# Transformer layer: differential causal attention, routed feed-forward, second causal attention

A Trainium2 kernel in raw Bass, and a series of changes to it. Each change is traced through the code, then its result is given.

The kernel keeps all tokens of `x_all` in SBUF and runs the phases A1, A2, A3, F, B and F in turn, each with its own instruction streams per engine. A1 normalises the tokens, projects them and splits queries and keys into three bf16 parts; A2 runs 16 jobs (eight groups of four heads, two batches). In A2 the PE makes scores for a masked row maximum, VectorE reduces them to `negm`, GpSimd splits `negm` into rows that are added to `rq`, and the PE then makes transposed scores that ScalarE exponentiates into the three slots of `ex`. `values` sums those against `v1`, whose column `A_V` is one, so the denominator comes with the numerator. Semaphores wrapped in `Count` order the engines; `ps` gives three banks to scores, one to the sums and two pairs to the items that feed VectorE.

## The inputs

The reference program's inputs, by name, type and shape:

~~~text
L0_attn_a_x: float32 [2, 1024, 128]
L0_attn_a_w_attn: float32 [128, 384]
L0_attn_a_w_proj: float32 [128, 128]
L0_attn_a_lambda_q1: float32 [4]
L0_attn_a_lambda_q2: float32 [4]
L0_attn_a_lambda_k1: float32 [4]
L0_attn_a_lambda_k2: float32 [4]
L0_attn_a_gamma: float32 [8]
L0_attn_b_Wq: float32 [128, 1024]
L0_attn_b_bq: float32 [1024]
L0_attn_b_Wk: float32 [128, 1024]
L0_attn_b_bk: float32 [1024]
L0_attn_b_Wv: float32 [128, 1024]
L0_attn_b_bv: float32 [1024]
L0_attn_b_Wo: float32 [1024, 128]
L0_attn_b_bo: float32 [128]
L0_ffn_W: float32 [128, 128]
L0_ffn_Wp: float32 [32, 128]
L0_ffn_bp: float32 [32]
L0_ffn_sim: float32 [32, 4]
L0_ffn_temp: float32 [1]
L0_ffn_Wd0: float32 [1, 128]
L0_ffn_Wu0: float32 [128, 1]
L0_ffn_Wd1: float32 [2, 128]
L0_ffn_Wu1: float32 [128, 2]
L0_ffn_Wd2: float32 [4, 128]
L0_ffn_Wu2: float32 [128, 4]
L0_ffn_Wd3: float32 [8, 128]
L0_ffn_Wu3: float32 [128, 8]
~~~

## The kernel

This version passes the check below. Parts that the changes do not touch are left out, as marked.

~~~python
from contextlib import ExitStack
import concourse.bass as bass
from concourse import mybir
F32 = mybir.dt.float32
BF16 = mybir.dt.bfloat16
ALU = mybir.AluOpType
ACT = mybir.ActivationFunctionType
X = mybir.AxisListType.X
P = 128
D = 128
BATCH = 2
T = 1024
NT = T // P
TILES = BATCH * NT
EPS = 1e-5
NEG = -1e30
BIG = 3e38
LAMBDA_INIT = 0.2
A_HD = 4
A_V = 8
GROUPS = 8
TERM_Q = (0, 0, 1, 0, 1, 2)
TERM_K = (0, 1, 0, 2, 1, 0)
M_ROW = len(TERM_Q) * A_HD
H = 16
C = 64
HID = H * C
QKV = 4 * HID
PROJ = 32
E = 4
R_PAD = 8
CLAMP_MAX = 4.605170185988092
FT = 4
class Count:
    def __init__(self, sem, per, first=0):
        self.sem, self.per, self.first, self.n = sem, per, first, 0
    def at(self, it, k):
        return it * self.per + (self.first + k)
    def next(self, it):
        self.n += 1
        return self.at(it, self.n)
    def check(self):
        assert self.n == self.per, (self.sem, self.n, self.per)
def phase_a1(nc, a, loads, x_all, k, t32, rows_q, rows_k, rq, rk, v1, sq):
    S = TILES // FT
    with ExitStack() as ctx:
        sb = lambda n, s, d=F32: ctx.enter_context(nc.sbuf_tensor("a1_" + n, s, d))
        sem = lambda n, per=0: Count(ctx.enter_context(nc.semaphore("a1_" + n)), per)
# ... lines 49 to 52 left out
        ps_t = ctx.enter_context(nc.psum_tensor("a1_ps_t", [P, 2, FT * P], F32))
        ps_qk = ctx.enter_context(nc.psum_tensor("a1_ps_qk", [P, 2, 2, FT * P], F32))
        ps_v = ctx.enter_context(nc.psum_tensor("a1_ps_v", [P, FT * P], F32))
        ps_n = ctx.enter_context(nc.psum_tensor("a1_ps_n", [PROJ, E], F32))
# ... lines 57 to 78 left out
        @block.sync
        def _(sp):
            sp.dma_start(x_all[:], a["x"]).then_inc(x_loaded.sem, 16)
            for name in rest[0::2]:
                sp.dma_start(k[name][:], a[name]).then_inc(loaded.sem, 16)
            sp.wait_ge(loaded.sem, 16 * len(rest))
        def parts(eng_ns, eng, step, rows, i, s):
            left = qk[:, i, cols(s)]
            for part in range(3):
                dst = rows[:, part, cols(s)]
                eng_ns.tensor_copy(dst, left).then_inc(step.sem, 1)
                eng.wait_ge(step.sem, step.next(0))
                if part < 2:
                    eng_ns.tensor_tensor(left, left, dst, ALU.subtract).then_inc(step.sem, 1)
                    eng.wait_ge(step.sem, step.next(0))
        @block.vector
        def _(dve):
            nc.vector.memset(k["ones3"][:], 1.0)
            nc.vector.memset(rq[:], 0.0)
            dve.wait_ge(x_loaded.sem, 16)
            layernorm_statistics(nc, dve, stat_step, x_all[:], xn, sq, st, 0)
            dve.wait_ge(rstd_ready.sem, 1)
            for s in range(S):
                nc.vector.tensor_tensor(xn[:, piece(s)], xn[:, piece(s)],
                                        st[:, 3, piece(s)].unsqueeze(2).broadcast_to([P, FT, D]), ALU.mult).then_inc(xn_ready.sem, 1)
            dve.wait_ge(loaded.sem, 16 * len(rest))
            lams = k["lams"]
            nc.vector.tensor_tensor(k["tmp"][:, 0:2, :], lams[:, 0:4:2, :], lams[:, 1:4:2, :], ALU.mult).then_inc(const_step.sem, 1)
# ... lines 107 to 113 left out
            for s in range(S):
                dve.wait_ge(qkv_taken.sem, 3 * s + 1)
                parts(nc.vector, dve, q_step, rows_q, 0, s)
            dve.wait_ge(norm_psum.sem, 1)
            nc.vector.tensor_copy(t32[:, 1, :], ps_n[:]).then_inc(const_step.sem, 1)
# ... lines 119 to 132 left out
            dve.wait_ge(const_step.sem, const_step.next(0))
            nc.vector.tensor_scalar(k["gamma8"][:], k["gamma"][:], 1.0 - LAMBDA_INIT, None, ALU.mult).then_inc(const_step.sem, 1)
            dve.wait_ge(const_step.sem, const_step.next(0))
            const_step.check()
        @block.gpsimd
        def _(pool):
            nc.gpsimd.memset(k["pw"][:], -0.5).then_inc(filled.sem, 1)
            nc.gpsimd.memset(k["ph"][:], 0.5).then_inc(filled.sem, 1)
            nc.gpsimd.memset(k["ones32"][:], 1.0).then_inc(filled.sem, 1)
            nc.gpsimd.memset(v1[:], 0.0).then_inc(filled.sem, 1)
            pool.wait_ge(filled.sem, 4)
            nc.gpsimd.memset(v1[:, :, :, A_V:A_V + 1], 1.0).then_inc(filled.sem, 1)
            nc.gpsimd.memset(rk[:], 1.0).then_inc(filled.sem, 1)
            pool.wait_ge(filled.sem, 3)
            pool.wait_ge(stat_step.sem, 5)
            nc.gpsimd.tensor_tensor(st[:, 3, :], st[:, 2, :], k["pw"][:, 0:TILES], ALU.pow).then_inc(rstd_ready.sem, 1)
            for s in range(S):
                pool.wait_ge(qkv_taken.sem, 3 * s + 2)
                parts(nc.gpsimd, pool, k_step, rows_k, 1, s)
            pool.wait_ge(const_step.sem, 5)
            nc.gpsimd.tensor_tensor(t32[:, 2, :], t32[:, 1, :], k["ph"][0:PROJ, 0:E], ALU.pow).then_inc(norm_ready.sem, 1)
        @block.scalar
        def _(act):
            for name in first:
                act.dma_start(k[name][:], a[name]).then_inc(first_loaded.sem, 16)
            for name in rest[1::2]:
                act.dma_start(k[name][:], a[name]).then_inc(loaded.sem, 16)
            def copy_xnT(s):
                act.wait_ge(xnT_psum.sem, s + 1)
                nc.scalar.copy(xnT[:, cols(s)], ps_t[:, s % 2]).then_inc(xnT_ready.sem, 1)
            copy_xnT(0)
            act.wait_ge(filled.sem, 5)
            for s in range(S):
                if s + 1 < S:
                    copy_xnT(s + 1)
                act.wait_ge(qkv_psum.sem, 3 * s + 1)
                nc.scalar.activation(qk[:, 0, cols(s)], ps_qk[:, s % 2, 0], ACT.Copy, scale=1.0 / A_HD).then_inc(qkv_taken.sem, 1)
                act.wait_ge(qkv_psum.sem, 3 * s + 2)
                nc.scalar.copy(qk[:, 1, cols(s)], ps_qk[:, s % 2, 1]).then_inc(qkv_taken.sem, 1)
                act.wait_ge(qkv_psum.sem, 3 * s + 3)
                nc.scalar.copy(v1[:, piece(s), :, 0:A_V], ps_v[:].rearrange("p (n v c) -> p n v c", n=FT, c=A_V)).then_inc(qkv_taken.sem, 1)
            act.wait_ge(const_step.sem, 3)
            nc.scalar.activation(k["lams"][:, 0, 0:2], k["lams"][:, 2, 0:2], ACT.Exp).then_inc(exps_done.sem, 1)
            nc.scalar.activation(t32[:, 4, 1:2], t32[:, 4, 0:1], ACT.Exp).then_inc(exps_done.sem, 1)
        @block.tensor
        def _(pe):
            def turn(s):
                pe.wait_ge(xn_ready.sem, s + 1)
                if s >= 2:
                    pe.wait_ge(xnT_ready.sem, s - 1)
                for n in range(FT):
                    last = nc.tensor.transpose(ps_t[:, s % 2, n * P:(n + 1) * P], xn[:, s * FT + n, :], k["ident"][:])
                last.then_inc(xnT_psum.sem, 1)
            pe.wait_ge(first_loaded.sem, 16 * len(first))
            turn(0)
            for s in range(S):
                if s + 1 < S:
                    turn(s + 1)
                pe.wait_ge(xnT_ready.sem, s + 1)
                for i in range(2):
                    if s >= 2:
                        pe.wait_ge(qkv_taken.sem, 3 * (s - 2) + i + 1)
                    nc.tensor.matmul(ps_qk[:, s % 2, i], k["w_attn"][:, i * D:(i + 1) * D], xnT[:, cols(s)],
                                     start=True, stop=True).then_inc(qkv_psum.sem, 1)
                if s >= 1:
                    pe.wait_ge(qkv_taken.sem, 3 * s)
                for n in range(FT):
                    last = nc.tensor.matmul(ps_v[:, n * P:(n + 1) * P], xnT[:, (s * FT + n) * P:(s * FT + n + 1) * P],
                                            k["w_attn"][:, 2 * D:3 * D], start=True, stop=True)
                last.then_inc(qkv_psum.sem, 1)
            pe.wait_ge(filled.sem, 3)
            pe.wait_ge(const_step.sem, 4)
            nc.tensor.matmul(ps_n[:], k["ones32"][:], t32[:, 0, :], start=True, stop=True).then_inc(norm_psum.sem, 1)
def layernorm_statistics(nc, dve, step, x, xn, sq, st, it):
    n = xn.shape[1]
# ... lines 208 to 218 left out
def phase_a2(nc, rows_q, rows_k, rq, rk, v1, att, k):
    JOBS = BATCH * GROUPS
    with ExitStack() as ctx:
        sb = lambda n, s, d=F32: ctx.enter_context(nc.sbuf_tensor("a2_" + n, s, d))
        sem = lambda n, per=1: Count(ctx.enter_context(nc.semaphore("a2_" + n)), per)
        negm = sb("negm", [P, 2, NT, 4])
        mrows = sb("mrows", [P, NT, P], BF16)
        ex = sb("ex", [P, 3, 4, 512])
        o_sb = sb("o_sb", [P, T])
        rd = sb("rd", [P, NT, 4])
        oh = sb("oh", [P, NT * 2, 2, A_V])
        bias_parts = sb("bias_parts", [P, 3, QKV // P], BF16)
        ps = ctx.enter_context(nc.psum_tensor("a2_ps", [P, 8, 512], F32))
        units = [(t, hh) for t in range(4) for hh in ((0, 1), (2, 3))] + [(t, (hh,)) for t in range(4, NT) for hh in range(4)]
        groups = [(0, sbk) for sbk in range(4)] + [(1, sbk) for sbk in range(NT)]
        U, G = len(units), len(groups)
        STEPS = 4 * G
        ST_SLOTS, ST_BANK, O_BANK, ITEM_BANK = 3, 0, 3, 4
        EARLY, EARLY_ROWS, TURN_ITEM = 5, 3, 6
        ready = sem("ready")
        scaled = sem("scaled", 2)
        bias_step = sem("bias_step", 5)
        bias_moved = ctx.enter_context(nc.semaphore("a2_bias_moved"))
        spread = [ctx.enter_context(nc.semaphore(f"a2_spread{g}")) for g in range(GROUPS)]
        SPREAD = 16 * 2 * 4 * len(TERM_Q)
        item_psum = sem("item_psum")
        item_taken = sem("item_taken")
        split_step = sem("split_step", 5)
        rows_added = sem("rows_added")
        st_psum = sem("st_psum", STEPS)
        exp_done = sem("exp_done", STEPS)
        values_done = sem("values_done", G)
        o_copied = sem("o_copied", 2)
        divided = sem("divided", 2)
        out_step = sem("out_step", 2)
        block = ctx.enter_context(nc.Block())
        def items(n):
            later = [("max", n + 1, u) for u in range(0 if n < 0 else EARLY, U) if n + 1 < JOBS]
            if n >= 1:
                later.insert(min(TURN_ITEM, len(later)), ("turn", n - 1, 0))
            early = [("max", n + 2, u) for u in range(EARLY) if n + 2 < JOBS]
            if n + 1 < JOBS:
                early.insert(min(EARLY_ROWS, len(early)), ("rows", n + 1, 0))
            return later + early
        ITEMS = [item for n in range(-1, JOBS) for item in items(n)] + [("turn", JOBS - 1, 0)]
        number = {item: i for i, item in enumerate(ITEMS)}
        def item_banks(i):
            return ps[:, ITEM_BANK + 2 * (i % 2):ITEM_BANK + 2 * (i % 2) + 2, :].rearrange("p a b -> p (a b)")
        def queries_of(half, sbk):
            lo = max(512 * half, sbk * P)
            return lo, 512 * half + 512
        @block.gpsimd
        def _(pool):
            def split(n):
                pool.wait_ge(item_taken.sem, number[("max", n, U - 1)] + 1)
                if n >= 1:
                    pool.wait_ge(item_psum.sem, number[("rows", n - 1, 0)] + 1)
                dst = mrows[:].rearrange("p n (h r) -> p n h r", h=4)
                for part in range(3):
                    rows = dst[:, :, :, M_ROW + part]
                    nc.gpsimd.tensor_copy(rows, negm[:, n % 2]).then_inc(split_step.sem, 1)
                    pool.wait_ge(split_step.sem, split_step.at(n, 2 * part + 1))
                    if part < 2:
                        nc.gpsimd.tensor_tensor(negm[:, n % 2], negm[:, n % 2], rows, ALU.subtract).then_inc(split_step.sem, 1)
                        pool.wait_ge(split_step.sem, split_step.at(n, 2 * part + 2))
            def combine(n):
                g, b = n // BATCH, n % BATCH
                pool.wait_ge(divided.sem, divided.at(n, 2))
                nc.gpsimd.tensor_scalar(oh[:, :, 1, :], oh[:, :, 1, :], k["lam"][:], None, ALU.mult).then_inc(out_step.sem, 1)
                pool.wait_ge(out_step.sem, out_step.at(n, 1))
                dst = att[:, b * NT:(b + 1) * NT, g * 2 * A_V:(g + 1) * 2 * A_V].rearrange("p n (v c) -> p n v c", v=2)
                heads = oh[:].rearrange("p (n v) s c -> p n v s c", n=NT)
                nc.gpsimd.tensor_tensor(dst, heads[:, :, :, 0, :], heads[:, :, :, 1, :], ALU.subtract).then_inc(out_step.sem, 1)
            nc.gpsimd.memset(mrows[:], 0.0).then_inc(ready.sem, 1)
            nc.gpsimd.tensor_scalar(k["wqkv"][:, 0, :], k["wqkv"][:, 0, :], 0.125, None, ALU.mult).then_inc(scaled.sem, 1)
            nc.gpsimd.tensor_scalar(k["bias"][0:HID // 32, :], k["bias"][0:HID // 32, :], 0.125, None, ALU.mult).then_inc(scaled.sem, 1)
            pool.wait_ge(scaled.sem, 2)
            for part in range(3):
                nc.gpsimd.tensor_copy(bias_parts[:, part, :], k["bias"][:]).then_inc(bias_step.sem, 1)
                pool.wait_ge(bias_step.sem, bias_step.next(0))
                if part < 2:
                    nc.gpsimd.tensor_tensor(k["bias"][:], k["bias"][:], bias_parts[:, part, :],
                                            ALU.subtract).then_inc(bias_step.sem, 1)
                    pool.wait_ge(bias_step.sem, bias_step.next(0))
            pool.wait_ge(ready.sem, 1)
            split(0)
            for n in range(JOBS):
                if n >= 1:
                    combine(n - 1)
                if n + 1 < JOBS:
                    split(n + 1)
            combine(JOBS - 1)
            pool.wait_ge(out_step.sem, out_step.at(JOBS - 1, 2))
        @block.sync
        def _(sp):
            def spread_rows(g):
                for h in range(4):
                    src = slice((4 * g + h) * A_HD, (4 * g + h + 1) * A_HD)
                    for t in range(len(TERM_Q)):
                        dst = slice(32 * h + t * A_HD, 32 * h + (t + 1) * A_HD)
                        sp.dma_start(rq[dst, g], rows_q[src, TERM_Q[t]]).then_inc(spread[g], 16)
                        sp.dma_start(rk[dst, g], rows_k[src, TERM_K[t]]).then_inc(spread[g], 16)
            spread_rows(0)
            sp.wait_ge(bias_step.sem, 5)
            for part in range(3):
                sp.dma_start(k["bias3"][part:part + 1].rearrange("p i c -> p (i c)"), bias_parts[:, part, :]).then_inc(bias_moved, 16)
            for g in range(1, GROUPS):
                spread_rows(g)
            sp.wait_ge(bias_moved, 48)
        @block.tensor
        def _(pe):
            def maximum_scores(n, u):
                i = number[("max", n, u)]
                g, b = n // BATCH, n % BATCH
                t, heads = units[u]
                if u == 0 and b == 0:
                    pe.wait_ge(spread[g], SPREAD)
                if i >= 2:
                    pe.wait_ge(item_taken.sem, i - 1)
                dst = item_banks(i)
                width = (t + 1) * P
                for at, hh in enumerate(heads):
                    r = slice(32 * hh, 32 * hh + 32)
                    for c in range(0, width, 512):
                        w = min(512, width - c)
                        nc.tensor.matmul(dst[:, 512 * at + c:512 * at + c + w], rq[r, g, b, t * P:(t + 1) * P], rk[r, g, b, c:c + w],
                                         start=True, stop=c + w < width)
                for at, hh in enumerate(heads):
                    c = 512 * at + t * P
                    last = nc.tensor.matmul(dst[:, c:c + P], k["ident_b"][:], k["mask"][:], start=False, stop=True)
                last.then_inc(item_psum.sem, 1)
            def maximum_rows(n):
                i = number[("rows", n, 0)]
                pe.wait_ge(item_taken.sem, i - 1)
                pe.wait_ge(split_step.sem, split_step.at(n, 5))
                for t in range(NT):
                    last = nc.tensor.matmul(item_banks(i)[:, t * P:(t + 1) * P], mrows[:, t, :], k["ident_b"][:], start=True, stop=True)
                last.then_inc(item_psum.sem, 1)
            def turn(n):
# ... lines 358 to 366 left out
                elif kind == "rows":
                    maximum_rows(n)
                else:
                    turn(n)
            def scores(n, at, hh):
                g, b = n // BATCH, n % BATCH
                half, sbk = groups[at]
                s = STEPS * n + 4 * at + hh
                if at == 0 and hh == 0:
                    pe.wait_ge(rows_added.sem, n + 1)
                if s >= ST_SLOTS:
                    pe.wait_ge(exp_done.sem, s - ST_SLOTS + 1)
                r = slice(32 * hh, 32 * hh + 32)
                lo, hi = queries_of(half, sbk)
                diagonal = lo == sbk * P
                dst = ps[:, ST_BANK + s % ST_SLOTS]
                last = nc.tensor.matmul(dst[:, 0:hi - lo], rk[r, g, b, sbk * P:(sbk + 1) * P], rq[r, g, b, lo:hi],
                                        start=True, stop=not diagonal)
                if diagonal:
                    last = nc.tensor.matmul(dst[:, 0:P], k["ident_b"][:], k["mask_t"][:], start=False, stop=True)
                last.then_inc(st_psum.sem, 1)
            def values(n, at):
                g, b = n // BATCH, n % BATCH
                half, sbk = groups[at]
                pe.wait_ge(exp_done.sem, exp_done.at(n, 4 * at + 4))
                if sbk == 0 and (n >= 1 or half == 1):
                    pe.wait_ge(o_copied.sem, 2 * n + half)
                lo, hi = queries_of(half, sbk)
                for hh in range(4):
                    last = nc.tensor.matmul(ps[32 * hh:32 * hh + 32, O_BANK, lo - 512 * half:512],
                                            v1[:, b * NT + sbk, 2 * g + hh // 2, :], ex[:, (G * n + at) % 3, hh, 0:hi - lo],
                                            start=sbk == 0, stop=sbk == (3 if half == 0 else NT - 1))
                last.then_inc(values_done.sem, 1)
            pe.wait_ge(ready.sem, 1)
            for kind, job, u in items(-1):
                item(kind, job, u)
            for n in range(JOBS):
                todo = items(n)
                given = 0
                for at in range(G):
                    for hh in range(4):
                        scores(n, at, hh)
                        while given < len(todo) and given * STEPS < (4 * at + hh + 1) * len(todo):
                            if todo[given][0] == "turn" and at < 2:
                                break
                            item(*todo[given])
# ... lines 413 to 415 left out
                    elif n >= 1:
                        values(n - 1, G - 1)
            values(JOBS - 1, G - 1)
            turn(JOBS - 1)
        @block.scalar
        def _(act):
            def copy_o(n, half):
                act.wait_ge(values_done.sem, values_done.at(n, 4 if half == 0 else G))
                if n >= 1:
                    act.wait_ge(item_psum.sem, number[("turn", n - 1, 0)] + 1)
                nc.scalar.copy(o_sb[:, 512 * half:512 * half + 512], ps[:, O_BANK]).then_inc(o_copied.sem, 1)
            for n in range(JOBS):
                for at, (half, sbk) in enumerate(groups):
                    for hh in range(4):
                        s = STEPS * n + 4 * at + hh
                        act.wait_ge(st_psum.sem, s + 1)
                        if G * n + at >= 3 and hh == 0:
                            act.wait_ge(values_done.sem, G * n + at - 2)
                        lo, hi = queries_of(half, sbk)
                        nc.scalar.activation(ex[:, (G * n + at) % 3, hh, 0:hi - lo], ps[:, ST_BANK + s % ST_SLOTS, 0:hi - lo],
                                             ACT.Exp).then_inc(exp_done.sem, 1)
                    if at == 0 and n >= 1:
                        copy_o(n - 1, 1)
                    if at == 4:
                        copy_o(n, 0)
            copy_o(JOBS - 1, 1)
        @block.vector
        def _(dve):
            def maximum(n, u):
                i = number[("max", n, u)]
                t, heads = units[u]
                dve.wait_ge(item_psum.sem, i + 1)
                if u == 0 and n >= 2:
                    dve.wait_ge(split_step.sem, split_step.at(n - 2, 5))
                src = item_banks(i).rearrange("p (h c) -> p h c", h=len(heads))[:, :, 0:(t + 1) * P]
                nc.vector.tensor_reduce(negm[:, n % 2, t, heads[0]:heads[-1] + 1], src, X, ALU.max,
                                        negate=True).then_inc(item_taken.sem, 1)
            def add_rows(n):
                g, b = n // BATCH, n % BATCH
                i = number[("rows", n, 0)]
                dve.wait_ge(item_psum.sem, i + 1)
                nc.vector.tensor_tensor(rq[:, g, b, :], rq[:, g, b, :], item_banks(i), ALU.add).then_inc(item_taken.sem, 1)
                dve.wait_ge(item_taken.sem, i + 1)
                dve.sem_inc(rows_added.sem, 1)
            def divide(n):
                i = number[("turn", n, 0)]
                dve.wait_ge(item_psum.sem, i + 1)
                if n >= 1:
                    dve.wait_ge(out_step.sem, out_step.at(n - 1, 2))
                o = item_banks(i).rearrange("p (a c) -> p a c", c=32)
                d = rd[:].rearrange("p n h -> p (n h)")
                nc.vector.reciprocal(d, o[:, :, A_V]).then_inc(divided.sem, 1)
                dve.wait_ge(divided.sem, divided.at(n, 1))
                nc.vector.tensor_tensor(oh[:].rearrange("p n s c -> p (n s) c"), o[:, :, 0:A_V],
                                        d.unsqueeze(2).broadcast_to([P, NT * 4, A_V]), ALU.mult).then_inc(divided.sem, 1)
                dve.wait_ge(divided.sem, divided.at(n, 2))
                dve.sem_inc(item_taken.sem, 1)
            def item(kind, n, u):
                if kind == "max":
                    maximum(n, u)
                elif kind == "rows":
                    add_rows(n)
                else:
                    divide(n)
            for n in range(-1, JOBS):
                for kind, job, u in items(n):
                    item(kind, job, u)
            divide(JOBS - 1)
def phase_a3(nc, x_all, att, w_proj, ident, gamma8):
    S = TILES // FT
    HV = D // A_V
    with ExitStack() as ctx:
        sb = lambda n, s, d=F32: ctx.enter_context(nc.sbuf_tensor("a3_" + n, s, d))
        sem = lambda n, per: Count(ctx.enter_context(nc.semaphore("a3_" + n)), per)
# ... lines 490 to 493 left out
        ps_t = ctx.enter_context(nc.psum_tensor("a3_ps_t", [P, TILES * P], F32))
        ps_o = ctx.enter_context(nc.psum_tensor("a3_ps_o", [P, TILES, D], F32))
# ... lines 496 to 507 left out
        def _(dve):
            a = att[:].rearrange("p n (h c) -> p (n h) c", c=A_V)
            nc.vector.tensor_tensor(sq[:], a, a, ALU.mult).then_inc(stat_step.sem, 1)
            dve.wait_ge(stat_step.sem, 1)
            nc.vector.tensor_reduce(ms[:, 0, :], sq[:], X, ALU.add).then_inc(stat_step.sem, 1)
            dve.wait_ge(stat_step.sem, 2)
            nc.vector.tensor_scalar(ms[:, 1, :], ms[:, 0, :], 1.0 / A_V, EPS, ALU.mult, ALU.add).then_inc(stat_step.sem, 1)
            dve.wait_ge(root_ready.sem, 1)
            nc.vector.reciprocal(ms[:, 3, :], ms[:, 2, :]).then_inc(stat_step.sem, 1)
            dve.wait_ge(stat_step.sem, 4)
            for s in range(S):
                nc.vector.tensor_tensor(nrm[:, heads(s)], a[:, heads(s)],
                                        ms[:, 3, heads(s)].unsqueeze(2).broadcast_to([P, FT * HV, A_V]), ALU.mult).then_inc(scaled.sem, 1)
                dve.wait_ge(scaled.sem, 2 * s + 1)
                nc.vector.tensor_tensor(nrm[:, heads(s)], nrm[:, heads(s)],
                                        gamma8[:].unsqueeze(1).broadcast_to([P, FT * HV, A_V]), ALU.mult).then_inc(scaled.sem, 1)
            for s in range(S):
                dve.wait_ge(o_psum.sem, s + 1)
                nc.vector.tensor_tensor(x_all[:, piece(s)], ps_o[:, piece(s)], x_all[:, piece(s)], ALU.add).then_inc(added.sem, 1)
            dve.wait_ge(added.sem, S)
        @block.scalar
        def _(act):
            act.wait_ge(stat_step.sem, 3)
            nc.scalar.activation(ms[:, 2, :], ms[:, 1, :], ACT.Sqrt).then_inc(root_ready.sem, 1)
            for s in range(S):
                act.wait_ge(nT_psum.sem, s + 1)
                nc.scalar.copy(nT[:, cols(s)], ps_t[:, cols(s)]).then_inc(nT_ready.sem, 1)
        @block.tensor
        def _(pe):
            for s in range(S):
                pe.wait_ge(scaled.sem, 2 * s + 2)
                for n in range(s * FT, (s + 1) * FT):
                    last = nc.tensor.transpose(ps_t[:, n * P:(n + 1) * P],
                                               nrm[:, n * HV:(n + 1) * HV, :].rearrange("p h c -> p (h c)"), ident[:])
                last.then_inc(nT_psum.sem, 1)
            for s in range(S):
                pe.wait_ge(nT_ready.sem, s + 1)
                for n in range(s * FT, (s + 1) * FT):
                    last = nc.tensor.matmul(ps_o[:, n, :], nT[:, n * P:(n + 1) * P], w_proj[:], start=True, stop=True)
                last.then_inc(o_psum.sem, 1)
def phase_f(nc, tag, x_all, k, out_dram):
    S = TILES // FT
    with ExitStack() as ctx:
        sb = lambda n, s, d=F32: ctx.enter_context(nc.sbuf_tensor(f"{tag}_{n}", s, d))
        sem = lambda n, per: Count(ctx.enter_context(nc.semaphore(f"{tag}_{n}")), per)
# ... lines 553 to 562 left out
        ps_a = ctx.enter_context(nc.psum_tensor(f"{tag}_ps_a", [P, TILES * P], F32))
        ps_b = ctx.enter_context(nc.psum_tensor(f"{tag}_ps_b", [P, TILES * P], F32))
# ... lines 565 to 585 left out
        stored = ctx.enter_context(nc.semaphore(f"{tag}_stored"))
# ... lines 587 to 591 left out
        def _(dve):
# ... lines 593 to 616 left out
            nc.vector.tensor_tensor(g[:, 1], g[:, 0], bc(2), ALU.subtract).then_inc(route_step.sem, 1)
            dve.wait_ge(exp_done.sem, 1)
            route_step.next(0)
            nc.vector.tensor_reduce(row(3), g[:, 2], X, ALU.add).then_inc(route_step.sem, 1)
# ... lines 621 to 646 left out
        @block.gpsimd
        def _(pool):
            pool.wait_ge(stat_step.sem, 5)
            nc.gpsimd.tensor_tensor(st[:, 3, :], st[:, 2, :], k["pw"][:, 0:TILES], ALU.pow).then_inc(rstd_ready.sem, 1)
            pool.wait_ge(route_step.sem, 1)
            nc.gpsimd.tensor_tensor(r1[:, 7, :], lg[:, :, E], k["ph"][:, 0:TILES], ALU.pow).then_inc(norm_ready.sem, 1)
        @block.scalar
        def _(act):
            for s in range(S):
                act.wait_ge(xnT_psum.sem, s + 1)
                nc.scalar.copy(xnT[:, cols(s)], ps_a[:, cols(s)]).then_inc(xnT_ready.sem, 1)
            act.wait_ge(route_step.sem, 6)
            nc.scalar.activation(g[:, 2], g[:, 1], ACT.Exp).then_inc(exp_done.sem, 1)
            for s in range(S):
                act.wait_ge(dT_psum.sem, s + 1)
                nc.scalar.copy(downT[:, cols(s)], ps_a[0:E * R_PAD, cols(s)]).then_inc(dT_ready.sem, 1)
        @block.tensor
        def _(pe):
            for s in range(S):
                pe.wait_ge(xn_ready.sem, s + 1)
                for n in range(s * FT, (s + 1) * FT):
                    last = nc.tensor.transpose(ps_a[:, tile(n)], xn[:, n, :], k["ident"][:])
                last.then_inc(xnT_psum.sem, 1)
            for s in range(S):
                pe.wait_ge(xnT_ready.sem, s + 1)
                nc.tensor.matmul(ps_b[0:PROJ, cols(s)], k["wpT"][:], xnT[:, cols(s)], start=True, stop=True).then_inc(p_psum.sem, 1)
            for n in range(TILES):
                nc.tensor.matmul(ps_d[:, n, :], xnT[:, tile(n)], k["wdT"][:], start=True, stop=True)
            for n in range(TILES):
                if n % FT == 0:
                    pe.wait_ge(pr_ready.sem, 2 * (n // FT) + 2)
                nc.tensor.matmul(ps_l[:, n, 0:E], pr[:, 0, tile(n)], k["simn"][:], start=True, stop=True)
                last = nc.tensor.matmul(ps_l[:, n, E:E + 1], pr[:, 1, tile(n)], k["ones32"][:, 0:1], start=True, stop=True)
            last.then_inc(l_psum.sem, 1)
            for n in range(TILES):
                nc.tensor.matmul(ps_o[:, n, :], xnT[:, tile(n)], k["wT"][:], start=n % FT == 0, stop=False)
            pe.wait_ge(chosen.sem, 1)
            for s in range(S):
                for n in range(s * FT, (s + 1) * FT):
                    last = nc.tensor.transpose(ps_a[0:E * R_PAD, tile(n)], down[:, n].rearrange("p e r -> p (e r)"), k["ident"][:])
                last.then_inc(dT_psum.sem, 1)
            for s in range(S):
                pe.wait_ge(dT_ready.sem, s + 1)
                for n in range(s * FT, (s + 1) * FT):
                    last = nc.tensor.matmul(ps_o[:, n, :], downT[:, tile(n)], k["wu"][:], start=False, stop=n % FT == FT - 1)
                last.then_inc(o_psum.sem, 1)
        if out_dram is not None:
            @block.sync
            def _(sp):
                for s in range(S):
                    sp.wait_ge(added.sem, s + 1)
                    sp.dma_start(out_dram[:, piece(s), :], x_all[:, piece(s), :]).then_inc(stored, 16)
                sp.wait_ge(stored, 16 * S)
def phase_b(nc, x_all, k):
    ROWS = 4
    FIRST = C // 2
    CH = ([(0, j, FIRST) for j in range(0, FIRST, ROWS)] + [(0, j, C - j) for j in range(FIRST, C, ROWS)]
          + [(1, j, FIRST - j) for j in range(0, FIRST, ROWS)])
    N = len(CH)
    BEGIN = (0, 16)
    AHEAD = 4
    P_SLOTS, EV_SLOTS = 8, 4
    IB = P // H
    Q_BANK, T_BANK, V_BANK, ACC_BANK = 0, 1, 2, 4
    HALF = HID // 2
    FINISH0_AT, FINISH1_AT, PROJECT_AT, RESIDUAL_AT = 18, 2, 4, 6
    XT_AT, KEY_AT, KEY_TAKEN_AT = 5, (7, 9), (8, 10)
    HJ_AT, SCAN_AT = (13, 15), (14, 16)
    Q1_AT, Q0_AT, V1_AT, V0_AT = 11, 19, 16, 23
    with ExitStack() as ctx:
        sb = lambda n, s, d=F32: ctx.enter_context(nc.sbuf_tensor("b_" + n, s, d))
        sem = lambda n, per: Count(ctx.enter_context(nc.semaphore("b_" + n)), per)
# ... lines 719 to 731 left out
        ps = ctx.enter_context(nc.psum_tensor("b_ps", [P, 8, 512], F32))
# ... lines 733 to 762 left out
        def chunk(ring, c):
            half, j0, n = CH[c]
            return ring[:, c % ring.shape[1], 0:ROWS * n * H].rearrange("p (j i h) -> p j i h", j=ROWS, h=H)
        def chunk_flat(ring, c):
            return ring[:, c % ring.shape[1], 0:ROWS * CH[c][2] * H]
# ... lines 768 to 770 left out
        def over_queries(t, c):
            return t.unsqueeze(2).broadcast_to([P, ROWS, CH[c][2], H])
        def values(c):
            j0 = CH[c][1]
            bank, j = V_BANK + j0 // FIRST, j0 % FIRST
            return ps[:, bank, j * H:(j + ROWS) * H].rearrange("p (j h) -> p j h", h=H)
        @block.vector
        def _(dve):
# ... lines 779 to 787 left out
            def scans(it, part):
# ... lines 789 to 792 left out
                nc.vector.tensor_tensor_scan(kmin[:, cols], k["reset_min"][:, 0:HALF], ps[:, T_BANK], 0.0,
                                             ALU.max, ALU.min).then_inc(scan_done.sem, 1)
            def maxima(it, half, last=False):
                q = ps[:, Q_BANK].rearrange("p (i h) -> p i h", h=H)
                t = ps[:, T_BANK].rearrange("p (i h) -> p i h", h=H)
# ... lines 798 to 817 left out
            def tile(it, buf, first, last):
                for c in range(N):
# ... lines 820 to 823 left out
                    if c == 0:
                        dve.wait_ge(v_psum.sem, v_psum.at(it, 2))
                    dve.wait_ge(exp_done.sem, exp_done.at(it, c + 1))
                    if c >= EV_SLOTS or not first:
                        dve.wait_ge(ev_summed.sem, ev_summed.at(it, c - EV_SLOTS + 1))
# ... lines 829 to 860 left out
        @block.gpsimd
        def _(pool):
            def shift(it, c):
                half = CH[c][0]
                pool.wait_ge(product.sem, product.at(it, c + 1))
                if c in BEGIN:
                    pool.wait_ge(m_step.sem, m_step.at(it, 3 * half + 3))
                pc = chunk(p_ring, c)
                nc.gpsimd.tensor_tensor(pc, pc, over_rows(m[:, half].rearrange("p i h -> p (i h)"), c),
                                        ALU.subtract).then_inc(shifted.sem, 1)
            def tile(it, buf, first, last):
                for c in range(N):
                    shift(it, c)
            pool.wait_ge(stat_step.sem, 5)
            nc.gpsimd.tensor_tensor(st[:, 3, :], st[:, 2, :], k["pw"][:, 0:TILES], ALU.pow).then_inc(rstd_ready.sem, 1)
            all_tiles(pool, tile)
        @block.scalar
        def _(act):
            def take_xt(it, buf):
                nc.scalar.copy(xt[:, buf], xnT[:, bass.ds(it * P, P)]).then_inc(xt_ready.sem, 1)
            def take_key(it, buf, part):
                act.wait_ge(key_psum.sem, key_psum.at(it, part + 1))
                nc.scalar.copy(key[:, buf, part * FIRST:(part + 1) * FIRST, :].rearrange("p j h -> p (j h)"),
                               ps[:, T_BANK]).then_inc(key_taken.sem, 1)
            def tile(it, buf, first, last):
                for c in range(N):
                    act.wait_ge(shifted.sem, shifted.at(it, c + 1))
                    pc = chunk_flat(p_ring, c)
                    nc.scalar.activation(pc, pc, ACT.Exp).then_inc(exp_done.sem, 1)
                    if not last and c == XT_AT:
                        take_xt(it + 1, 1 - buf)
                    if not last and c in KEY_TAKEN_AT:
                        take_key(it + 1, 1 - buf, KEY_TAKEN_AT.index(c))
            for s in range(TILES // FT):
                act.wait_ge(xnT_psum.sem, s + 1)
                nc.scalar.copy(xnT[:, s * FT * P:(s + 1) * FT * P], ps[:, ACC_BANK + s]).then_inc(xnT_ready.sem, 1)
            act.wait_ge(xnT_ready.sem, TILES // FT)
            take_xt(0, 0)
            for part in range(2):
                take_key(0, 0, part)
            all_tiles(act, tile)
        @block.tensor
        def _(pe):
# ... lines 904 to 923 left out
            def vals(it, buf, part):
                linear(V_BANK + part, buf, 2, part).then_inc(v_psum.sem, 1)
# ... lines 926 to 945 left out
            def tile(it, buf, first, last):
                for c in range(N):
                    half = CH[c][0]
                    if c in BEGIN and not first:
                        pe.wait_ge(finish_step.sem, finish_step.at(it - 1, 2 * half + 2))
                    pe.wait_ge(exp_done.sem, exp_done.at(it, c + 1))
                    add_up(p_ring, ACC_BANK + 2 * half + 1, c).then_inc(p_summed.sem, 1)
                    if not first and c == PROJECT_AT:
# ... lines 954 to 960 left out
                    if not last and c in HJ_AT:
                        if c == HJ_AT[0]:
                            pe.wait_ge(m_step.sem, m_step.at(it, 6))
                        keys_by_head(it + 1, 1 - buf, HJ_AT.index(c))
                    if not last and c == V1_AT:
                        pe.wait_ge(ev_done.sem, ev_done.at(it, 16))
                        vals(it + 1, 1 - buf, 1)
                    if not last and c == Q0_AT:
                        queries(it + 1, 1 - buf, 0)
                    if c == V0_AT and not last:
                        pe.wait_ge(ev_done.sem, ev_done.at(it, N))
                        vals(it + 1, 1 - buf, 0)
# ... lines 973 to 990 left out
def build(nc, a, out):
    with ExitStack() as ctx, ExitStack() as ctx_a:
        sb = lambda n, s, d=F32: ctx.enter_context(nc.sbuf_tensor(n, s, d))
        sb_a = lambda n, s, d=F32: ctx_a.enter_context(nc.sbuf_tensor(n, s, d))
# ... lines 995 to 1004 left out
        for name, shape in (("pw", [P, 64]), ("ph", [P, 64]), ("ones32", [PROJ, PROJ]), ("simn", [PROJ, E]), ("lam", [P, 1]),
                            ("gamma8", [P, A_V]), ("tmp", [P, 4, A_HD])):
            k[name] = sb("k_" + name, shape)
        k["ones3"] = sb("ones3", [3, P], BF16)
        k["bias3"] = sb("bias3", [3, 4, HID], BF16)
        t32 = sb("t32", [PROJ, 6, E])
        for name, shape, dt in (
            ("w_attn", [P, 3 * D], F32), ("w_proj", [P, D], F32), ("ident_b", [P, P], BF16), ("mask", [P, P], BF16),
            ("mask_t", [P, P], BF16),
            ("bias", [P, QKV // P], F32), ("lams", [P, 4, A_HD], F32), ("gamma", [P, A_V], F32),
        ):
            k[name] = sb_a("k_" + name, shape, dt)
            loads.append(name)
        rows_q = sb_a("rows_q", [P, 3, BATCH * T], BF16)
        rows_k = sb_a("rows_k", [P, 3, BATCH * T], BF16)
        rq = sb_a("rq", [P, GROUPS, BATCH, T], BF16)
        rk = sb_a("rk", [P, GROUPS, BATCH, T], BF16)
        v1 = sb_a("v1", [P, TILES, GROUPS * 2, 32])
        att = sb_a("att", [P, TILES, D])
        phase_a1(nc, a, loads, x_all, k, t32, rows_q, rows_k, rq, rk, v1, att)
        phase_a2(nc, rows_q, rows_k, rq, rk, v1, att, k)
        phase_a3(nc, x_all, att, k["w_proj"], k["ident"], k["gamma8"])
        ctx_a.close()
        phase_f(nc, "f1", x_all, k, None)
        phase_b(nc, x_all, k)
        phase_f(nc, "f2", x_all, k, out)
def kernel(**inputs):
    import ml_dtypes
    import numpy as np
# ... lines 1034 to 1036 left out
    A, B, F = "L0_attn_a_", "L0_attn_b_", "L0_ffn_"
# ... lines 1038 to 1062 left out
    arrays["ident"] = np.eye(P, dtype=np.float32)
    arrays["ident_b"] = np.eye(P, dtype=np.float32).astype(bf)
    later = np.triu(np.ones((P, P), np.float32), 1)
    arrays["mask"] = (NEG * later).astype(bf)
    arrays["mask_t"] = (NEG * later.T).astype(bf)
    arrays["rank4"] = rows(np.arange(E, 0, -1).astype(np.float32))
    first = (np.arange(HID // 2) % C == 0)
    arrays["reset_max"] = rows(np.where(first, -BIG, BIG).astype(bf))
    arrays["reset_min"] = rows(np.where(first, BIG, -BIG).astype(bf))
    nc = bacc.Bacc("TRN2", target_bir_lowering=False, num_devices=1)
    feeds, args = {}, {}
    for name, v in arrays.items():
        v = np.ascontiguousarray(v)
        feeds[f"in_{name}"] = v
        args[name] = nc.dram_tensor(f"in_{name}", v.shape, mybir.dt.from_np(v.dtype), kind="ExternalInput").ap()
    args["x"] = args["x"].rearrange("b (n p) d -> p (b n) d", p=P)
    out = nc.dram_tensor("out", x.shape, F32, kind="ExternalOutput").ap()
# ... lines 1080 to 1083 left out
~~~

## The check

Each version is built for the chip and then run in the instruction-level simulator with its race detector on. The run must end, and the outputs must be finite and agree with the reference within bounds. A version can fail by a data race (a PSUM bank conflict among them), a semaphore race, a deadlock, NaN or inf, wrong values, a read of memory that it has not written, or a refusal by the build. The simulator fills memory that was never written with NaN and refuses most reads of bytes that still belong to an earlier tile.

## Change 1, to the kernel above

~~~diff
--- before.py
+++ after.py
@@ -235,6 +235,8 @@
         STEPS = 4 * G
         ST_SLOTS, ST_BANK, O_BANK, ITEM_BANK = 3, 0, 3, 4
         EARLY, EARLY_ROWS, TURN_ITEM = 5, 3, 6
+        DIAGONAL = [at for at, (half, sbk) in enumerate(groups) if sbk * P >= 512 * half]
+        masked = sem("masked", len(DIAGONAL))
         ready = sem("ready")
         scaled = sem("scaled", 2)
         bias_step = sem("bias_step", 5)
@@ -281,6 +283,11 @@
                     if part < 2:
                         nc.gpsimd.tensor_tensor(negm[:, n % 2], negm[:, n % 2], rows, ALU.subtract).then_inc(split_step.sem, 1)
                         pool.wait_ge(split_step.sem, split_step.at(n, 2 * part + 2))
+            def mask(n, at):
+                pool.wait_ge(exp_done.sem, exp_done.at(n, 4 * at + 4))
+                block_diagonal = ex[:, (G * n + at) % 3, :, 0:P]
+                nc.gpsimd.affine_select(block_diagonal, block_diagonal, [[0, 4], [1, P]], ALU.is_ge, 0.0, base=0,
+                                        channel_multiplier=-1).then_inc(masked.sem, 1)
             def combine(n):
                 g, b = n // BATCH, n % BATCH
                 pool.wait_ge(divided.sem, divided.at(n, 2))
@@ -303,10 +310,12 @@
             pool.wait_ge(ready.sem, 1)
             split(0)
             for n in range(JOBS):
-                if n >= 1:
-                    combine(n - 1)
-                if n + 1 < JOBS:
-                    split(n + 1)
+                for at in DIAGONAL:
+                    mask(n, at)
+                    if at == 2 and n >= 1:
+                        combine(n - 1)
+                    if at == 9 and n + 1 < JOBS:
+                        split(n + 1)
             combine(JOBS - 1)
             pool.wait_ge(out_step.sem, out_step.at(JOBS - 1, 2))
         @block.sync
@@ -378,17 +387,15 @@
                     pe.wait_ge(exp_done.sem, s - ST_SLOTS + 1)
                 r = slice(32 * hh, 32 * hh + 32)
                 lo, hi = queries_of(half, sbk)
-                diagonal = lo == sbk * P
                 dst = ps[:, ST_BANK + s % ST_SLOTS]
-                last = nc.tensor.matmul(dst[:, 0:hi - lo], rk[r, g, b, sbk * P:(sbk + 1) * P], rq[r, g, b, lo:hi],
-                                        start=True, stop=not diagonal)
-                if diagonal:
-                    last = nc.tensor.matmul(dst[:, 0:P], k["ident_b"][:], k["mask_t"][:], start=False, stop=True)
-                last.then_inc(st_psum.sem, 1)
+                nc.tensor.matmul(dst[:, 0:hi - lo], rk[r, g, b, sbk * P:(sbk + 1) * P], rq[r, g, b, lo:hi],
+                                 start=True, stop=True).then_inc(st_psum.sem, 1)
             def values(n, at):
                 g, b = n // BATCH, n % BATCH
                 half, sbk = groups[at]
                 pe.wait_ge(exp_done.sem, exp_done.at(n, 4 * at + 4))
+                if at in DIAGONAL:
+                    pe.wait_ge(masked.sem, masked.at(n, DIAGONAL.index(at) + 1))
                 if sbk == 0 and (n >= 1 or half == 1):
                     pe.wait_ge(o_copied.sem, 2 * n + half)
                 lo, hi = queries_of(half, sbk)
~~~

The causal masking of diagonal score blocks moves from a `mask_t` matmul in `scores` to a gpsimd `affine_select` on `ex` after the exponential, signalled through `masked`. Two things are to be checked: whether the pool order of `mask`, `combine` and `split` never waits on PE work queued behind `values`, and whether `affine_select` keeps exactly the entries of `ex` whose query is not before the key.

`DIAGONAL` is [0, 1, 2, 3, 8, 9, 10, 11], the groups where `lo == sbk * P` held. `mask` waits for `exp_done.at(n, 4 * at + 4)`, all four heads, and `values` for `masked` at 8n + index + 1. `values` trails `scores` by a group, as `values(n - 1, G - 1)` shows. With 26 items the turn, index 6, leaves in group 2; in job 14, with 21 items, in group 3. Only `values` of groups up to 1 precede it, masked before `combine`. The last maximum, index 19 (18 in job 0), leaves in group 8, or 10 in job 14, behind `values` of groups up to 8; `split` follows `mask(n, 9)`. No circle closes.

In `ex` the partition is the key and the column the query. `[[0, 4], [1, P]]` with base 0 and `channel_multiplier=-1` gives column minus partition for each head, and `ALU.is_ge` keeps query at or after key. Other entries are replaced by 0.0, whatever their size, and leave both numerator and column `A_V`. ScalarE reuses a slot only after `values_done`, which follows `masked`. Both places hold.

Verdict: it passes the check.

Result: the version passed the check.

## Change 2, on top of change 1

~~~diff
--- before.py
+++ after.py
@@ -142,7 +142,10 @@
             nc.gpsimd.memset(v1[:], 0.0).then_inc(filled.sem, 1)
             pool.wait_ge(filled.sem, 4)
             nc.gpsimd.memset(v1[:, :, :, A_V:A_V + 1], 1.0).then_inc(filled.sem, 1)
-            nc.gpsimd.memset(rk[:], 1.0).then_inc(filled.sem, 1)
+            nc.gpsimd.memset(rk[:], 0.0).then_inc(filled.sem, 1)
+            pool.wait_ge(filled.sem, 6)
+            for h in range(4):
+                nc.gpsimd.memset(rk[32 * h:32 * h + 32, :, h, :], 1.0).then_inc(filled.sem, 1)
             pool.wait_ge(filled.sem, 3)
             pool.wait_ge(stat_step.sem, 5)
             nc.gpsimd.tensor_tensor(st[:, 3, :], st[:, 2, :], k["pw"][:, 0:TILES], ALU.pow).then_inc(rstd_ready.sem, 1)
@@ -241,8 +244,9 @@
         scaled = sem("scaled", 2)
         bias_step = sem("bias_step", 5)
         bias_moved = ctx.enter_context(nc.semaphore("a2_bias_moved"))
-        spread = [ctx.enter_context(nc.semaphore(f"a2_spread{g}")) for g in range(GROUPS)]
-        SPREAD = 16 * 2 * 4 * len(TERM_Q)
+        queries_spread = [ctx.enter_context(nc.semaphore(f"a2_queries_spread{g}")) for g in range(GROUPS)]
+        keys_spread = [ctx.enter_context(nc.semaphore(f"a2_keys_spread{slot}")) for slot in range(3)]
+        SPREAD = 16 * 4 * len(TERM_Q)
         item_psum = sem("item_psum")
         item_taken = sem("item_taken")
         split_step = sem("split_step", 5)
@@ -320,19 +324,31 @@
             pool.wait_ge(out_step.sem, out_step.at(JOBS - 1, 2))
         @block.sync
         def _(sp):
-            def spread_rows(g):
+            def spread_queries(g):
                 for h in range(4):
                     src = slice((4 * g + h) * A_HD, (4 * g + h + 1) * A_HD)
-                    for t in range(len(TERM_Q)):
-                        dst = slice(32 * h + t * A_HD, 32 * h + (t + 1) * A_HD)
-                        sp.dma_start(rq[dst, g], rows_q[src, TERM_Q[t]]).then_inc(spread[g], 16)
-                        sp.dma_start(rk[dst, g], rows_k[src, TERM_K[t]]).then_inc(spread[g], 16)
-            spread_rows(0)
+                    for t, part in enumerate(TERM_Q):
+                        sp.dma_start(rq[32 * h + t * A_HD:32 * h + (t + 1) * A_HD, g], rows_q[src, part]).then_inc(queries_spread[g], 16)
+            def spread_keys(n):
+                g, b = n // BATCH, n % BATCH
+                if n >= 3:
+                    sp.wait_ge(exp_done.sem, exp_done.at(n - 3, STEPS))
+                for h in range(4):
+                    src = slice((4 * g + h) * A_HD, (4 * g + h + 1) * A_HD)
+                    for t, part in enumerate(TERM_K):
+                        sp.dma_start(rk[32 * h + t * A_HD:32 * h + (t + 1) * A_HD, n % 3, h],
+                                     rows_k[src, part, b * T:(b + 1) * T]).then_inc(keys_spread[n % 3], 16)
+            spread_keys(0)
+            spread_queries(0)
+            spread_keys(1)
             sp.wait_ge(bias_step.sem, 5)
             for part in range(3):
                 sp.dma_start(k["bias3"][part:part + 1].rearrange("p i c -> p (i c)"), bias_parts[:, part, :]).then_inc(bias_moved, 16)
+            spread_keys(2)
             for g in range(1, GROUPS):
-                spread_rows(g)
+                spread_queries(g)
+            for n in range(3, JOBS):
+                spread_keys(n)
             sp.wait_ge(bias_moved, 48)
         @block.tensor
         def _(pe):
@@ -341,16 +357,17 @@
                 g, b = n // BATCH, n % BATCH
                 t, heads = units[u]
                 if u == 0 and b == 0:
-                    pe.wait_ge(spread[g], SPREAD)
+                    pe.wait_ge(queries_spread[g], SPREAD)
+                if u == 0:
+                    pe.wait_ge(keys_spread[n % 3], SPREAD * (n // 3 + 1))
                 if i >= 2:
                     pe.wait_ge(item_taken.sem, i - 1)
                 dst = item_banks(i)
                 width = (t + 1) * P
                 for at, hh in enumerate(heads):
-                    r = slice(32 * hh, 32 * hh + 32)
                     for c in range(0, width, 512):
                         w = min(512, width - c)
-                        nc.tensor.matmul(dst[:, 512 * at + c:512 * at + c + w], rq[r, g, b, t * P:(t + 1) * P], rk[r, g, b, c:c + w],
+                        nc.tensor.matmul(dst[:, 512 * at + c:512 * at + c + w], rq[:, g, b, t * P:(t + 1) * P], rk[:, n % 3, hh, c:c + w],
                                          start=True, stop=c + w < width)
                 for at, hh in enumerate(heads):
                     c = 512 * at + t * P
@@ -385,10 +402,9 @@
                     pe.wait_ge(rows_added.sem, n + 1)
                 if s >= ST_SLOTS:
                     pe.wait_ge(exp_done.sem, s - ST_SLOTS + 1)
-                r = slice(32 * hh, 32 * hh + 32)
                 lo, hi = queries_of(half, sbk)
                 dst = ps[:, ST_BANK + s % ST_SLOTS]
-                nc.tensor.matmul(dst[:, 0:hi - lo], rk[r, g, b, sbk * P:(sbk + 1) * P], rq[r, g, b, lo:hi],
+                nc.tensor.matmul(dst[:, 0:hi - lo], rk[:, n % 3, hh, sbk * P:(sbk + 1) * P], rq[:, g, b, lo:hi],
                                  start=True, stop=True).then_inc(st_psum.sem, 1)
             def values(n, at):
                 g, b = n // BATCH, n % BATCH
@@ -1025,7 +1041,7 @@
         rows_q = sb_a("rows_q", [P, 3, BATCH * T], BF16)
         rows_k = sb_a("rows_k", [P, 3, BATCH * T], BF16)
         rq = sb_a("rq", [P, GROUPS, BATCH, T], BF16)
-        rk = sb_a("rk", [P, GROUPS, BATCH, T], BF16)
+        rk = sb_a("rk", [P, 3, 4, T], BF16)
         v1 = sb_a("v1", [P, TILES, GROUPS * 2, 32])
         att = sb_a("att", [P, TILES, D])
         phase_a1(nc, a, loads, x_all, k, t32, rows_q, rows_k, rq, rk, v1, att)
~~~

`rk` becomes a three-slot ring by job, with one zero-padded 128-partition block per head, and score matmuls contract over all partitions. Two things are to be checked: whether the zero and per-head one fills of `rk` are complete before `spread_keys` writes and the matmuls read it, and whether the `exp_done` wait in `spread_keys` covers every reader of the slot being overwritten.

`filled` stands at 5 after the constants and `v1`, and `nc.gpsimd.memset(rk[:], 0.0)` makes 6. `pool.wait_ge(filled.sem, 6)` completes these before the four per-head fills, which add 7 to 10. The next wait, `pool.wait_ge(filled.sem, 3)`, is already met, so the Pool moves on while those fills run.

`spread_keys` waits for all 48 exponentials of job n - 3, each behind its score matmul. The maximum matmuls ended earlier, because `scores` waits for `rows_added`, which follows `split` and the last unit's `item_taken`. Slot reuse holds.

After `stat_step`, which counts VectorE work, the Pool issues `ALU.pow` on `st[:, 3, :]`, 128 partitions, where core 2 serves 32 to 47. The fill with h = 1 is 32 partitions wide from 32, a span that cores 0 and 1 can carry between them, core 0 on 32 to 47. The Trainium skill's GPSIMD Engine Reference says consecutive Pool instructions are no barrier between cores. Two cores can then write the same 16 partitions with no wait between: a data race.

Verdict: it fails with a data race.

Result: the version failed with a data race.

~~~text
RaceCondition: Serialization hazard (Pool instruction with Q7 core 0 writing SBUF partitions 32-47 then Pool instruction with Q7 core 2 writing SBUF partitions 32-47): the earlier instruction is Pool instruction #12 and engine Pool is only synchronized with Pool instructions through #10 when the current instruction issues; two Q7 cores both reading, or both writing, the same 16 SBUF partitions at the same time can corrupt data and hang the Pool engine (seen on trn2 hardware). Make the Pool engine wait for the earlier instruction's completion before it issues the current one.
Earlier instruction:
I-166 :  PL Memset out=[dt.bfloat16@rk_set+394240:[[12288, 32], [4096, 3], [1, 1024]]] mode=Const constant=16256  update:S[a1_filled]++1
Current instruction:
[cut]
~~~

## Change 3, to the kernel above

~~~diff
--- before.py
+++ after.py
@@ -378,13 +378,9 @@
                     pe.wait_ge(exp_done.sem, s - ST_SLOTS + 1)
                 r = slice(32 * hh, 32 * hh + 32)
                 lo, hi = queries_of(half, sbk)
-                diagonal = lo == sbk * P
                 dst = ps[:, ST_BANK + s % ST_SLOTS]
-                last = nc.tensor.matmul(dst[:, 0:hi - lo], rk[r, g, b, sbk * P:(sbk + 1) * P], rq[r, g, b, lo:hi],
-                                        start=True, stop=not diagonal)
-                if diagonal:
-                    last = nc.tensor.matmul(dst[:, 0:P], k["ident_b"][:], k["mask_t"][:], start=False, stop=True)
-                last.then_inc(st_psum.sem, 1)
+                nc.tensor.matmul(dst[:, 0:hi - lo], rk[r, g, b, sbk * P:(sbk + 1) * P], rq[r, g, b, lo:hi],
+                                 start=True, stop=True).then_inc(st_psum.sem, 1)
             def values(n, at):
                 g, b = n // BATCH, n % BATCH
                 half, sbk = groups[at]
~~~

The `mask_t` matmul on diagonal blocks is removed from `scores`, which now issues one matmul per step and signals `st_psum` from it. Two things are to be checked: whether each `ST_BANK` slot is complete when its single `st_psum` increment fires, and whether entries of `ex` with key later than query contribute nothing to the sums formed in `values`.

Each step s writes `ps[:, ST_BANK + s % ST_SLOTS]` with one matmul, `start=True, stop=True`, over columns 0 to hi - lo, and increments `st_psum` on that matmul. ScalarE waits for s + 1 and reads exactly those columns; the PE returns to a bank only after `exp_done` reaches s - 2. There are 48 increments for 48 steps in a job, and the slot is complete when read. This place holds.

In eight of the twelve groups `lo` equals `sbk * P`, so the first 128 columns of the block hold the same tokens as its 128 keys. Partition p is the key and column c the query, and 128 * 127 / 2 = 8128 entries per head have p > c. Their exponent is the plain score minus the maximum, which is finite, so `ACT.Exp` in general writes positive numbers. No line between the exponential and `values` clears them, and `values` contracts over all 128 partitions.

Query 0 thus sums 128 keys of its block in place of one, in the numerator and in column `A_V` alike. The attention sees later tokens, and the output is wrong.

Verdict: it gives wrong values.

Result: the version gave wrong values.

~~~text
output 0 (2, 1024, 128): relative error 2.927e-01 (under 2e-2 is asked for); farthest at (1, 20, 121): 5.191944122314453 for -4.895389556884766
~~~

## Change 4, on top of change 1

~~~diff
--- before.py
+++ after.py
@@ -142,8 +142,11 @@
             nc.gpsimd.memset(v1[:], 0.0).then_inc(filled.sem, 1)
             pool.wait_ge(filled.sem, 4)
             nc.gpsimd.memset(v1[:, :, :, A_V:A_V + 1], 1.0).then_inc(filled.sem, 1)
-            nc.gpsimd.memset(rk[:], 1.0).then_inc(filled.sem, 1)
-            pool.wait_ge(filled.sem, 3)
+            nc.gpsimd.memset(rk[:], 0.0).then_inc(filled.sem, 1)
+            pool.wait_ge(filled.sem, 6)
+            for h in range(4):
+                nc.gpsimd.memset(rk[32 * h:32 * h + 32, :, h, :], 1.0).then_inc(filled.sem, 1)
+            pool.wait_ge(filled.sem, 10)
             pool.wait_ge(stat_step.sem, 5)
             nc.gpsimd.tensor_tensor(st[:, 3, :], st[:, 2, :], k["pw"][:, 0:TILES], ALU.pow).then_inc(rstd_ready.sem, 1)
             for s in range(S):
@@ -241,8 +244,9 @@
         scaled = sem("scaled", 2)
         bias_step = sem("bias_step", 5)
         bias_moved = ctx.enter_context(nc.semaphore("a2_bias_moved"))
-        spread = [ctx.enter_context(nc.semaphore(f"a2_spread{g}")) for g in range(GROUPS)]
-        SPREAD = 16 * 2 * 4 * len(TERM_Q)
+        queries_spread = [ctx.enter_context(nc.semaphore(f"a2_queries_spread{g}")) for g in range(GROUPS)]
+        keys_spread = [ctx.enter_context(nc.semaphore(f"a2_keys_spread{slot}")) for slot in range(3)]
+        SPREAD = 16 * 4 * len(TERM_Q)
         item_psum = sem("item_psum")
         item_taken = sem("item_taken")
         split_step = sem("split_step", 5)
@@ -320,19 +324,31 @@
             pool.wait_ge(out_step.sem, out_step.at(JOBS - 1, 2))
         @block.sync
         def _(sp):
-            def spread_rows(g):
+            def spread_queries(g):
                 for h in range(4):
                     src = slice((4 * g + h) * A_HD, (4 * g + h + 1) * A_HD)
-                    for t in range(len(TERM_Q)):
-                        dst = slice(32 * h + t * A_HD, 32 * h + (t + 1) * A_HD)
-                        sp.dma_start(rq[dst, g], rows_q[src, TERM_Q[t]]).then_inc(spread[g], 16)
-                        sp.dma_start(rk[dst, g], rows_k[src, TERM_K[t]]).then_inc(spread[g], 16)
-            spread_rows(0)
+                    for t, part in enumerate(TERM_Q):
+                        sp.dma_start(rq[32 * h + t * A_HD:32 * h + (t + 1) * A_HD, g], rows_q[src, part]).then_inc(queries_spread[g], 16)
+            def spread_keys(n):
+                g, b = n // BATCH, n % BATCH
+                if n >= 3:
+                    sp.wait_ge(exp_done.sem, exp_done.at(n - 3, STEPS))
+                for h in range(4):
+                    src = slice((4 * g + h) * A_HD, (4 * g + h + 1) * A_HD)
+                    for t, part in enumerate(TERM_K):
+                        sp.dma_start(rk[32 * h + t * A_HD:32 * h + (t + 1) * A_HD, n % 3, h],
+                                     rows_k[src, part, b * T:(b + 1) * T]).then_inc(keys_spread[n % 3], 16)
+            spread_keys(0)
+            spread_queries(0)
+            spread_keys(1)
             sp.wait_ge(bias_step.sem, 5)
             for part in range(3):
                 sp.dma_start(k["bias3"][part:part + 1].rearrange("p i c -> p (i c)"), bias_parts[:, part, :]).then_inc(bias_moved, 16)
+            spread_keys(2)
             for g in range(1, GROUPS):
-                spread_rows(g)
+                spread_queries(g)
+            for n in range(3, JOBS):
+                spread_keys(n)
             sp.wait_ge(bias_moved, 48)
         @block.tensor
         def _(pe):
@@ -341,16 +357,17 @@
                 g, b = n // BATCH, n % BATCH
                 t, heads = units[u]
                 if u == 0 and b == 0:
-                    pe.wait_ge(spread[g], SPREAD)
+                    pe.wait_ge(queries_spread[g], SPREAD)
+                if u == 0:
+                    pe.wait_ge(keys_spread[n % 3], SPREAD * (n // 3 + 1))
                 if i >= 2:
                     pe.wait_ge(item_taken.sem, i - 1)
                 dst = item_banks(i)
                 width = (t + 1) * P
                 for at, hh in enumerate(heads):
-                    r = slice(32 * hh, 32 * hh + 32)
                     for c in range(0, width, 512):
                         w = min(512, width - c)
-                        nc.tensor.matmul(dst[:, 512 * at + c:512 * at + c + w], rq[r, g, b, t * P:(t + 1) * P], rk[r, g, b, c:c + w],
+                        nc.tensor.matmul(dst[:, 512 * at + c:512 * at + c + w], rq[:, g, b, t * P:(t + 1) * P], rk[:, n % 3, hh, c:c + w],
                                          start=True, stop=c + w < width)
                 for at, hh in enumerate(heads):
                     c = 512 * at + t * P
@@ -385,10 +402,9 @@
                     pe.wait_ge(rows_added.sem, n + 1)
                 if s >= ST_SLOTS:
                     pe.wait_ge(exp_done.sem, s - ST_SLOTS + 1)
-                r = slice(32 * hh, 32 * hh + 32)
                 lo, hi = queries_of(half, sbk)
                 dst = ps[:, ST_BANK + s % ST_SLOTS]
-                nc.tensor.matmul(dst[:, 0:hi - lo], rk[r, g, b, sbk * P:(sbk + 1) * P], rq[r, g, b, lo:hi],
+                nc.tensor.matmul(dst[:, 0:hi - lo], rk[:, n % 3, hh, sbk * P:(sbk + 1) * P], rq[:, g, b, lo:hi],
                                  start=True, stop=True).then_inc(st_psum.sem, 1)
             def values(n, at):
                 g, b = n // BATCH, n % BATCH
@@ -1025,7 +1041,7 @@
         rows_q = sb_a("rows_q", [P, 3, BATCH * T], BF16)
         rows_k = sb_a("rows_k", [P, 3, BATCH * T], BF16)
         rq = sb_a("rq", [P, GROUPS, BATCH, T], BF16)
-        rk = sb_a("rk", [P, GROUPS, BATCH, T], BF16)
+        rk = sb_a("rk", [P, 3, 4, T], BF16)
         v1 = sb_a("v1", [P, TILES, GROUPS * 2, 32])
         att = sb_a("att", [P, TILES, D])
         phase_a1(nc, a, loads, x_all, k, t32, rows_q, rows_k, rq, rk, v1, att)
~~~

`rk` is rebuilt as a three-slot ring holding zero-padded keys per head, contracted over all partitions, and the pool waits for `filled` to reach ten. Two things are to be checked: whether a ring slot is rewritten by `spread_keys` only after all matmuls of its earlier job have read it, and whether the ten `filled` increments match the memsets issued and order the overlapping fills of `rk`.

Slot `n % 3` of job n - 3 has two kinds of reader. `spread_keys(n)` waits for `exp_done.at(n - 3, STEPS)`, all 48 steps, and each exponential waited for its score matmul through `st_psum`. The maximum matmuls end sooner: `scores` waits for `rows_added`, which follows `maximum_rows`, `split` and the `item_taken` count of unit 23. New keys are awaited as 24 DMAs of 16, `SPREAD` = 384, times n // 3 + 1. Job n's first maximum leaves during job n - 2, when every score of job n - 3 is already issued, so SP's wait closes no circle. The slot is free when rewritten.

`filled` reaches 3 with the constants, 5 with `v1`, 6 with the zero fill and 10 with four fills of ones. `pool.wait_ge(filled.sem, 6)` stands between the zeros and the ones that overwrite them, and `pool.wait_ge(filled.sem, 10)` before the full-width `ALU.pow`. Ten memsets, ten increments. Block h then holds zeros outside quadrant h, and rows 24 to 31 there stay one for the maximum, so contracting over 128 partitions gives one head's score.

Verdict: it passes the check.

Result: the version passed the check.
